# A change to a kernel

A Trainium2 kernel in Tile for eight cores. Each change is traced through the code before it is run; then its result is given, and at the end why.

## The inputs

From the reference program:

~~~python
kernel_name = 'mk_xattn_ffn_d1_seqx_r4_5dd2bf'
~~~

The reference program's inputs, by name, type and shape, before any split over the cores:

~~~text
x: bfloat16 [4, 1024, 256]
ctx_1024: bfloat16 [4, 154, 256]
L0_xattn_Wq: bfloat16 [256, 256]
L0_xattn_bq: bfloat16 [256]
L0_xattn_Wk: bfloat16 [256, 256]
L0_xattn_bk: bfloat16 [256]
L0_xattn_Wv: bfloat16 [256, 256]
L0_xattn_bv: bfloat16 [256]
L0_xattn_Wo: bfloat16 [256, 256]
L0_xattn_bo: bfloat16 [256]
L0_ffn_router_w: bfloat16 [256, 8]
L0_ffn_router_b: bfloat16 [8]
L0_ffn_expert_up: bfloat16 [8, 1024, 256]
L0_ffn_expert_down: bfloat16 [8, 256, 1024]
~~~

## The kernel

This version passes the check below.

~~~python
from concourse import bass, mybir
from concourse.replica_groups import CoreAddress, get_dma_mask_from_physical, logical_to_physical_core_id
BF = mybir.dt.bfloat16
F32 = mybir.dt.float32
F16 = mybir.dt.float16
I32 = mybir.dt.int32
U32 = mybir.dt.uint32
ACTF = mybir.ActivationFunctionType
ALU = mybir.AluOpType
AX = mybir.AxisListType
ENG = mybir.EngineType
GROUP = [list(range(8))]
T, D, H, S, E = 512, 256, 16, 154, 8
HT = 256
NS = 512
EPS = 1e-5
CORES = ("core_a", "core_b", "hbm")
def input_shard_spec():
    return {
        "x": (("core_a", "core_b"), "hbm", None),
        "ctx_1024": (("core_a", "core_b"), None, None),
        "L0_ffn_expert_up": (None, CORES, None),
        "L0_ffn_expert_down": (None, None, CORES),
    }
def kernel(tc, ins, outs):
    nc = tc.nc
    out = outs[0]
    V, A, P, G = nc.vector, nc.scalar, nc.tensor, nc.gpsimd
    with tc.sbuf_pool(name="sb", bufs=1) as sb, tc.psum_pool(name="ps", bufs=1) as ps:
        def b1(shape, dt, name):
            return ps.tile(shape, dt, tag="b1", bufs=4, name=name)
        def b2(shape, dt, name):
            return ps.tile(shape, dt, tag="b2", bufs=2, name=name)
        wall = sb.tile([128, 4, 8, 2, 512], BF, name="wall")
        obig = sb.tile([128, 8, 4, D], BF, name="obig")
        with tc.collective(replica_groups=GROUP, shared_outs=[wall[:], obig[:]], sems=7) as cc:
            with tc.manual_schedule(engines={ENG.PE, ENG.Activation, ENG.DVE, ENG.Pool, ENG.SP}):
                body(tc, nc, ins, out, V, A, P, G, sb, b1, b2, wall, obig, cc)
def body(tc, nc, ins, out, V, A, P, G, sb, b1, b2, wall, obig, cc):
    x = sb.tile([128, 4, D], BF, name="x")
    w4 = sb.tile([128, 4, 2, D], BF, name="w4")
    ctx = sb.tile([77, 2, D], BF, name="ctx")
    up = sb.tile([128, 8, D], BF, name="up")
    dn = sb.tile([128, 8, 2, 128], BF, name="dn")
    rows = sb.tile([128, 4, D], BF, name="rows")
    rw = sb.tile([128, 2, E], BF, name="rw")
    rb = sb.tile([128, E], BF, name="rb")
    ident = sb.tile([128, 128], BF, name="ident")
    ones = sb.tile([128, 128], BF, name="ones")
    avg = sb.tile([128, 128], BF, name="avg")
    m8 = sb.tile([128, 8], BF, name="m8")
    m2 = sb.tile([128, 4], BF, name="m2")
    tri = sb.tile([128, 128], BF, name="tri")
    warm = sb.tile([128, 512], BF, name="warm")
    iota = sb.tile([128, NS], F16, name="iota")
    e8 = sb.tile([128, E], F32, name="e8")
    cmin = sb.tile([1, 2, E], F32, name="cmin")
    epst = sb.tile([128, 1], F32, name="epst")
    nhalf = sb.tile([128, 2], F32, name="nhalf")
    econst = sb.tile([128, 1], F32, name="econst")
    cT = sb.tile([128, 2, S], BF, name="cT")
    ct4 = sb.tile([128, 2, 4, 32], BF, name="ct4")
    kT = sb.tile([128, 2, 160], BF, name="kT")
    va = sb.tile([128, H, 17], BF, name="va")
    vt = sb.tile([128, 4, 4, 17], BF, name="vt")
    yes = [sb.tile([128, 2, HT], BF, name="ye%d" % i) for i in range(2)]
    xgs = [sb.tile([128, 2, 768], BF, name="xg%d" % h) for h in range(2)]
    xv = ins["x"][0].rearrange("(n p) d -> p n d", p=128)
    upv = ins["L0_ffn_expert_up"].rearrange("e p d -> p e d")
    dnv = ins["L0_ffn_expert_down"].rearrange("e (p t) f -> p e t f", t=2)
    def load_w(eng, i, nm):
        eng.dma_start(out=w4[:, i], in_=ins["L0_xattn_" + nm].rearrange("(t p) d -> p t d", p=128))
    V.memset(rb[:], 0.0)
    nc.sync.dma_start(out=x[:, 0:2], in_=xv[:, 0:2])
    nc.scalar.dma_start(out=ctx[:], in_=ins["ctx_1024"][0].rearrange("(p t) d -> p t d", t=2))
    load_w(nc.scalar, 0, "Wk")
    load_w(nc.sync, 2, "Wq")
    nc.sync.dma_start(out=up[:, 0:4], in_=upv[:, 0:4])
    nc.sync.dma_start(out=dn[:, 0:4], in_=dnv[:, 0:4])
    load_w(nc.sync, 1, "Wv")
    nc.sync.dma_start(out=x[:, 2:4], in_=xv[:, 2:4])
    nc.sync.dma_start(out=up[:, 4:8], in_=upv[:, 4:8])
    nc.sync.dma_start(out=dn[:, 4:8], in_=dnv[:, 4:8])
    load_w(nc.sync, 3, "Wo")
    nc.sync.dma_start(out=rw[:], in_=ins["L0_ffn_router_w"].rearrange("(t p) e -> p t e", p=128))
    nc.sync.dma_start(out=rb[0:1], in_=ins["L0_ffn_router_b"].rearrange("(o d) -> o d", o=1))
    A.preload_act_table_set("natural_log_exp_and_others")
    V.memset(rows[:], 0.0)
    V.memset(ones[:], 1.0)
    V.memset(avg[:], 1.0 / 128)
    V.memset(warm[:], 0.0)
    V.memset(ident[:], 1.0)
    V.memset(m8[:], 1.0)
    V.memset(m2[:], 1.0)
    V.memset(tri[:], 1.0)
    V.memset(epst[:], EPS)
    V.memset(nhalf[:], -0.5)
    V.memset(econst[:], 2.718281828459045)
    V.memset(cmin[:, 0], 1.0)
    V.memset(cmin[:, 1], 0.0)
    V.memset(kT[:], 0.0)
    V.memset(ct4[:], 0.0)
    V.memset(va[:, :, 16:17], 1.0)
    for i, nm in ((1, "bk"), (0, "bq"), (2, "bv"), (3, "bo")):
        G.dma_start(out=rows[0:1, i], in_=ins["L0_xattn_" + nm].rearrange("(o d) -> o d", o=1))
        if i == 0:
            G.affine_select(out=ident[:], in_=ident[:], compare_op=ALU.is_equal, fill=0.0, base=0,
                            pattern=[[-1, 128]], channel_multiplier=1)
    G.affine_select(out=m8[:], in_=m8[:], compare_op=ALU.is_ge, fill=0.0, base=0,
                    pattern=[[-16, 8]], channel_multiplier=1)
    G.affine_select(out=m8[:], in_=m8[:], compare_op=ALU.is_ge, fill=0.0, base=15,
                    pattern=[[16, 8]], channel_multiplier=-1)
    G.affine_select(out=m2[:], in_=m2[:], compare_op=ALU.is_ge, fill=0.0, base=0,
                    pattern=[[-32, 4]], channel_multiplier=1)
    G.affine_select(out=m2[:], in_=m2[:], compare_op=ALU.is_ge, fill=0.0, base=25,
                    pattern=[[32, 4]], channel_multiplier=-1)
    G.affine_select(out=tri[:], in_=tri[:], compare_op=ALU.is_gt, fill=0.0, base=0,
                    pattern=[[1, 128]], channel_multiplier=-1)
    G.iota(iota[:], pattern=[[1, NS]], base=0, channel_multiplier=0, allow_small_or_imprecise_dtypes=True)
    G.iota(e8[:], pattern=[[1, E]], base=0, channel_multiplier=0, allow_small_or_imprecise_dtypes=True)
    G.tensor_copy(out=vt[:, :, :, 16], in_=m2[:, None, :].to_broadcast([128, 4, 4]))
    def pads():
        for tl in xgs:
            G.memset(tl[:, :, NS:768], 0.0)
        for tl in yes:
            G.memset(tl[:], 0.0)
    wT = sb.tile([128, 4, 2, D], BF, name="wT")
    bcol = sb.tile([128, 4], F32, name="bcol")
    bob = sb.tile([128, 2, 128], BF, name="bob")
    km = sb.tile([128, 2, 8, 128], BF, name="km")
    kt = sb.tile([128, 2, 8, 32], BF, name="kt")
    xT = sb.tile([128, 4, 2, 128], BF, name="xT")
    qT = sb.tile([128, 2, T], BF, name="qT")
    x1 = sb.tile([128, 4, D], F32, name="x1")
    xb = sb.tile([128, 4, D], BF, name="xb")
    lg = sb.tile([128, 4, E], F32, name="lg")
    ob = sb.tile([128, 4, D], BF, name="ob")
    wmine = sb.tile([128, 4, 2, 512], BF, name="wmine")
    hs = [{"ks": (2 * h, 2 * h + 1), "h": h} for h in range(2)]
    def tl(h, shape, dt, nm):
        t_ = sb.tile(shape, dt, name="%s%d" % (nm, h))
        hs[h][nm] = t_
        return t_
    def weight_T(i, copy, ps=b1):
        pt = ps([128, 2, D], BF, "pt")
        for di in range(2):
            for do in range(2):
                P.transpose(pt[:, di, do * 128:(do + 1) * 128], w4[:, i, do, di * 128:(di + 1) * 128], ident[:])
        copy(out=wT[:, i], in_=pt[:])
    def bias_cols(i, dst, copy=V.tensor_copy, wide=None):
        pb = b1([128, 2], F32, "pb")
        for t in range(2):
            P.matmul(pb[:, t:t + 1], lhsT=rows[:, i, t * 128:(t + 1) * 128], rhs=ones[:, 0:1], start=True, stop=True)
        copy(out=dst, in_=pb[:, :, None].to_broadcast([128, 2, wide]) if wide else pb[:])
    def ln_stats(h, src, nm):
        st, mv = tl(h, [128, 2, 6], F32, nm + "st"), tl(h, [128, 2, 2], F32, nm)
        for i, k in enumerate(hs[h]["ks"]):
            V.bn_stats(out=st[:, i], in_=src[:, k])
        for i in range(2):
            V.bn_aggr(out=mv[:, i], in_=st[:, i])
    def rstd1(h):
        rs = tl(h, [128, 2], F32, "rs1")
        if h == 0:
            A.activation(out=rs[:], in_=hs[h]["l1"][:, :, 1], func=ACTF.Ln, bias=epst[:])
            A.activation(out=rs[:], in_=rs[:], func=ACTF.Exp, scale=-0.5)
        else:
            G.tensor_scalar(out=rs[:], in0=hs[h]["l1"][:, :, 1], scalar1=EPS, scalar2=None, op0=ALU.add)
            G.tensor_tensor(out=rs[:], in0=rs[:], in1=nhalf[:], op=ALU.pow)
    def normal(h, eng, src, dst, mv, rs):
        for i, k in enumerate(hs[h]["ks"]):
            eng.tensor_scalar(out=dst[:, k], in0=src[:, k], scalar1=mv[:, i, 0:1], scalar2=rs[:, i:i + 1],
                              op0=ALU.subtract, op1=ALU.mult)
    xn = sb.tile([128, 4, D], BF, name="xn")
    def xn_T(h, copy):
        xnT = tl(h, [128, 2, HT], BF, "xnT")
        pt = b1([128, 2, HT], BF, "pt")
        for i, k in enumerate(hs[h]["ks"]):
            for d in range(2):
                P.transpose(pt[:, d, i * 128:(i + 1) * 128], xn[:, k, d * 128:(d + 1) * 128], ident[:])
        copy(out=xnT[:], in_=pt[:])
    def q_mm(h):
        pq = hs[h]["pq"] = b1([128, 2, HT], F32, "pq")
        for t in range(2):
            for d in range(2):
                P.matmul(pq[:, t], lhsT=wT[:, 2, d, t * 128:(t + 1) * 128], rhs=hs[h]["xnT"][:, d],
                         start=d == 0, stop=d == 1)
    def q_out(h, t, act):
        qs = slice(h * HT, (h + 1) * HT)
        pq = hs[h]["pq"][:, t]
        if act:
            A.activation(out=qT[:, t, qs], in_=pq, func=ACTF.Identity, bias=bcol[:, t:t + 1])
        else:
            V.tensor_scalar(out=qT[:, t, qs], in0=pq, scalar1=bcol[:, t:t + 1], scalar2=None, op0=ALU.add)
    def mask_keys(eng, t, g):
        hsl = slice(4 * g, 4 * g + 4)
        eng.tensor_tensor(out=km[:, t, hsl], in0=kT[:, t, None, 0:128].to_broadcast([128, 4, 128]),
                          in1=m8[:, hsl, None].to_broadcast([128, 4, 128]), op=ALU.mult)
    def mask_tail(eng, t):
        eng.tensor_tensor(out=kt[:, t], in0=kT[:, t, None, 128:160].to_broadcast([128, 8, 32]),
                          in1=m8[:, :, None].to_broadcast([128, 8, 32]), op=ALU.mult)
    def chunk_T(c, copy, ps=b1):
        pt = ps([128, 2, 512], BF, "pt")
        for j in range(2):
            e = 2 * c + j
            for b in range(2):
                P.transpose(pt[:, j, b * 128:(b + 1) * 128], up[:, e, b * 128:(b + 1) * 128], ident[:])
                P.transpose(pt[:, j, 256 + b * 128:384 + b * 128], dn[:, e, b], ident[:])
        hs[0]["chunk"] = pt
        if copy:
            chunk_out(c, copy)
    def chunk_out(c, copy):
        copy(out=wmine[:, c], in_=hs[0]["chunk"][:])
    def chunk_send(c):
        inc = cc.remote_dma_broadcast_einops(
            wall[:, c].rearrange("p r e f -> p r (e f)"), wmine[:, c].rearrange("p e f -> p (e f)"),
            remote_sem=cc.sems[c], repeat="R p f -> S p R f")
        cc.wait_inc(cc.sems[c], inc, acquire=[wall[:, c]])
    def raw_T(h, copy):
        pt = b1([128, 2, 2, 128], BF, "pt")
        for i in range(2):
            for d in range(2):
                P.transpose(pt[:, i, d], x[:, 2 * h + i, d * 128:(d + 1) * 128], ident[:])
        copy(out=xT[:, 2 * h:2 * h + 2], in_=pt[:])
    def values():
        pv = b1([128, 2, D], F32, "pv")
        for i in range(2):
            for d in range(2):
                P.matmul(pv[:, i], lhsT=cT[:, d, 0:128] if i == 0 else ct4[:, d].rearrange("p a b -> p (a b)"),
                         rhs=wT[:, 1, d], start=d == 0, stop=False)
            P.matmul(pv[:, i], lhsT=ones[:], rhs=rows[:, 2], start=False, stop=True)
        V.tensor_copy(out=va[:, :, 0:16], in_=pv[:, 0].rearrange("p (h d) -> p h d", h=H))
        V.tensor_tensor(out=vt[:, :, :, 0:16], in0=pv[:, 1].rearrange("p (g h d) -> p g h d", g=4, h=4),
                        in1=m2[:, None, :, None].to_broadcast([128, 4, 4, 16]), op=ALU.mult)
    def score_pre(h):
        hs[h]["psc"] = b2([128, 4, HT], F32, "psc")
        return hs[h]["psc"][:, 0:2].rearrange("p a b -> p (a b)")
    def score(h, u, now=True):
        psc = hs[h].pop("psc", None) or b2([128, 4, HT], F32, "psc")
        for j in range(4):
            if u < 4:
                t = u // 2
                lhsT = km[:, t, (4 * u + j) % 8]
            else:
                t = j // 2
                lhsT = kt[:, t, 4 * (j % 2):4 * (j % 2) + 4].rearrange("p a b -> p (a b)")
            P.matmul(psc[:, j], lhsT=lhsT, rhs=qT[:, t, h * HT:(h + 1) * HT], start=True, stop=True)
        hs[h]["psc", u] = psc
        if now:
            score_exp(h, u)
    def score_exp(h, u):
        psc = hs[h]["psc", u]
        pe = sb.tile([128, 4, HT], BF, tag="pe", bufs=5, name="pe")
        A.activation(out=pe[:], in_=psc[:], func=ACTF.Exp, scale=0.25)
        hs[h]["pe", u] = pe
    def attend(h, u, pavs=None, lhs=None, tiles=(0, 1)):
        if "pav" not in hs[h]:
            hs[h]["pav"] = [b1([128, H, 17], F32, "pav%d" % k) for k in range(2)]
        for k in range(2):
            for j in range(4):
                if u < 4:
                    o, rhs = hs[h]["pav"][k][:, 4 * u + j, :], va[:, 4 * u + j, :]
                else:
                    o, rhs = hs[h]["pav"][k][:, 4 * j:4 * j + 4, :], vt[:, j]
                P.matmul(o, lhsT=hs[h]["pe", u][:, j, k * 128:(k + 1) * 128], rhs=rhs, start=u == 0 and j == 0,
                         stop=(u == 4 and j == 3), skip_group_check=True)
    def norm_sums(h, k):
        if k == 0:
            tl(h, [128, 2, H], F32, "rl")
        V.reciprocal(out=hs[h]["rl"][:, k], in_=hs[h]["pav"][k][:, :, 16])
    def sum_check(h):
        rc, ok = tl(h, [128, 2, H], F32, "rc"), tl(h, [128, 2, H], BF, "ok")
        V.tensor_scalar(out=rc[:], in0=hs[h]["rl"][:], scalar1=1e-20, scalar2=1e20, op0=ALU.max, op1=ALU.min)
        V.tensor_tensor(out=ok[:], in0=rc[:], in1=hs[h]["rl"][:], op=ALU.is_equal)
    def sum_flag(h):
        pf = b1([128, 2 * H], F32, "pf")
        P.matmul(pf[:], lhsT=ones[:], rhs=hs[h]["ok"][:].rearrange("p k h -> p (k h)"), start=True, stop=True)
        fl = tl(h, [1, 1], I32, "fl")
        with nc.allow_low_precision(reason="a count of at most 4096 is exact"):
            V.tensor_reduce(out=fl[:], in_=pf[0:1], axis=AX.X, op=ALU.add)
    def unless_safe(h, gelu):
        good = nc.values_load(hs[h]["fl"][:], engines=[ENG.PE, ENG.Activation, ENG.DVE], min_val=0,
                              max_val=256 * H, skip_runtime_bounds_check_because="a count of at most 4096 rows")
        with tc.If(good < 256 * H, preferred_fallthrough_block=False):
            if gelu:
                A.preload_act_table_set("natural_log_exp_and_others")
            for i in range(2):
                attend_max(h, i)
                post_pre(h, i)
                post_mm(h, i)
            for i in range(2):
                post_stats(h, i)
            post_aggr(h)
            A.activation(out=hs[h]["rs2"][:], in_=hs[h]["l2"][:, :, 1], func=ACTF.Ln, bias=epst[:])
            A.activation(out=hs[h]["rs2"][:], in_=hs[h]["rs2"][:], func=ACTF.Exp, scale=-0.5)
            post_copy(h, V.tensor_copy)
            if gelu:
                A.preload_act_table_set("gelu_and_others")
    def attend_max(h, i):
        tok = slice((2 * h + i) * 128, (2 * h + i + 1) * 128)
        for c in range(2):
            for g in range(2):
                pm = b1([128, 4, 128], F32, "pm")
                P.matmul(pm[:], lhsT=qT[:, c, tok], rhs=km[:, c, 4 * g:4 * g + 4], start=True, stop=True)
                A.copy(out=sm[:, 4 * g:4 * g + 4, 0:128], in_=pm[:])
            pm = b1([128, 8, 32], F32, "pm")
            P.matmul(pm[:], lhsT=qT[:, c, tok], rhs=kt[:, c], start=True, stop=True)
            A.copy(out=sm[:, :, 128:S], in_=pm[:, :, 0:26])
            V.tensor_reduce(out=mx[:], in_=sm[:], axis=AX.X, op=ALU.max)
            V.tensor_tensor(out=sm[:], in0=sm[:], in1=mx[:, :, None].to_broadcast([128, 8, S]), op=ALU.subtract)
            V.memset(et[:], 0.0)
            A.activation(out=em[:], in_=sm[:, :, 0:128], func=ACTF.Exp, scale=0.25)
            A.activation(out=et[:, :, 0:26], in_=sm[:, :, 128:S], func=ACTF.Exp, scale=0.25)
            pT = b1([128, 8, 128], BF, "pm")
            for j in range(8):
                P.transpose(pT[:, j], em[:, j], ident[:])
            V.tensor_copy(out=eT[:, 0:8], in_=pT[:])
            pT = b1([128, 2, 128], BF, "pm")
            for j in range(2):
                P.transpose(pT[:, j], et[:, 4 * j:4 * j + 4].rearrange("p a b -> p (a b)"), ident[:])
            V.tensor_copy(out=eT[:, 8:10], in_=pT[:])
            pa = b1([128, 8, 17], F32, "pm")
            for j in range(8):
                P.matmul(pa[:, j], lhsT=eT[:, j], rhs=va[:, 8 * c + j], start=j == 0, stop=False, skip_group_check=True)
            for j in range(2):
                P.matmul(pa[:, 4 * j:4 * j + 4], lhsT=eT[:, 8 + j], rhs=vt[:, 2 * c + j], start=False, stop=j == 1,
                         skip_group_check=True)
            V.reciprocal(out=mx[:], in_=pa[:, :, 16])
            V.tensor_tensor(out=hs[h]["ao"][:, i, 8 * c:8 * c + 8], in0=pa[:, :, 0:16],
                            in1=mx[:, :, None].to_broadcast([128, 8, 16]), op=ALU.mult)
        av = hs[h]["ao"][:, i].rearrange("p h d -> p (h d)")
        pT = b1([128, 2, 128], BF, "pm")
        for d in range(2):
            P.transpose(pT[:, d], av[:, d * 128:(d + 1) * 128], ident[:])
        V.tensor_copy(out=hs[h]["aT"][:, i], in_=pT[:])
    sm = sb.tile([128, 8, S], F32, name="sm")
    mx = sb.tile([128, 8], F32, name="mx")
    em = sb.tile([128, 8, 128], BF, name="em")
    et = sb.tile([128, 8, 32], BF, name="et")
    eT = sb.tile([128, 10, 128], BF, name="eT")
    def attn_out(h, k):
        if k == 0:
            tl(h, [128, 2, H, 16], BF, "ao")
        V.tensor_tensor(out=hs[h]["ao"][:, k], in0=hs[h]["pav"][k][:, :, 0:16],
                        in1=hs[h]["rl"][:, k, :, None].to_broadcast([128, H, 16]), op=ALU.mult)
    def attn_T(h, i, copy, ps=b1):
        pt = ps([128, 2, 128], BF, "pt")
        if i == 0:
            tl(h, [128, 2, 2, 128], BF, "aT")
        av = hs[h]["ao"][:, i].rearrange("p h d -> p (h d)")
        for d in range(2):
            P.transpose(pt[:, d], av[:, d * 128:(d + 1) * 128], ident[:])
        copy(out=hs[h]["aT"][:, i], in_=pt[:])
    rw2 = sb.tile([128, 2, 2, E], BF, name="rw2")
    mw2 = sb.tile([128, 3, 2, E], BF, name="mw2")
    rbb = sb.tile([128, E], F32, name="rbb")
    def split(dst, src, shape, nm):
        hi32 = sb.tile(shape, F32, name=nm)
        G.tensor_copy(out=dst[0], in_=src)
        G.tensor_copy(out=hi32[:], in_=dst[0])
        G.tensor_tensor(out=dst[1], in0=src, in1=hi32[:], op=ALU.subtract)
    def router_weights1():
        pr = b1([128, 2, E], F32, "pr")
        for d in range(2):
            P.matmul(pr[:, 0], lhsT=ones[:], rhs=rw[:, d], start=d == 0, stop=d == 1)
        P.matmul(pr[:, 1], lhsT=ones[:], rhs=rb[:], start=True, stop=True)
        rwc = sb.tile([128, 2, E], F32, name="rwc")
        for d in range(2):
            V.scalar_tensor_tensor(out=rwc[:, d], in0=pr[:, 0], scalar=-1.0 / D, in1=rw[:, d],
                                   op0=ALU.mult, op1=ALU.add)
        V.tensor_copy(out=rbb[:], in_=pr[:, 1])
        split((rw2[:, :, 0], rw2[:, :, 1]), rwc[:], [128, 2, E], "rwh")
    def router_weights2():
        pr = b1([128, 3, E], F32, "pr")
        for i in range(2):
            for o in range(2):
                for w in range(2):
                    P.matmul(pr[:, i], lhsT=w4[:, 3, o, i * 128:(i + 1) * 128], rhs=rw2[:, o, w],
                             start=o + w == 0, stop=o + w == 2)
        for o in range(2):
            for w in range(2):
                P.matmul(pr[:, 2], lhsT=bob[:, o], rhs=rw2[:, o, w], start=o + w == 0, stop=o + w == 2)
        mw = sb.tile([128, 3, E], F32, name="mw")
        A.copy(out=mw[:], in_=pr[:])
        split((mw2[:, :, 0], mw2[:, :, 1]), mw[:], [128, 3, E], "mwh")
    def post_pre(h, i):
        if ("po", i) not in hs[h]:
            hs[h]["po", i] = b1([128, D], F32, "po")
        po = hs[h]["po", i]
        P.matmul(po[:], lhsT=ones[:], rhs=rows[:, 3], start=True, stop=False)
        P.matmul(po[:], lhsT=ident[:], rhs=x[:, 2 * h + i], start=False, stop=False)
    def post_mm(h, i):
        po = hs[h]["po", i]
        for d in range(2):
            P.matmul(po[:], lhsT=hs[h]["aT"][:, i, d], rhs=wT[:, 3, d], start=False, stop=d == 1)
    def post_stats(h, i):
        if "l2" not in hs[h]:
            tl(h, [128, 2, 6], F32, "l2st")
            tl(h, [128, 2, 2], F32, "l2")
        V.bn_stats(out=hs[h]["l2st"][:, i], in_=hs[h]["po", i][:])
    def post_aggr(h):
        for i in range(2):
            V.bn_aggr(out=hs[h]["l2"][:, i], in_=hs[h]["l2st"][:, i])
    def post_copy(h, copy):
        for i in range(2):
            copy(out=x1[:, 2 * h + i], in_=hs[h]["po", i][:])
    def post_logits(h):
        if "pl" not in hs[h]:
            hs[h]["pl"] = b1([128, 2, E], F32, "pl")
        pl = hs[h]["pl"]
        for i, k in enumerate(hs[h]["ks"]):
            ops = [(avg[:], mw2[:, 2, w]) for w in range(2)]
            ops += [(xT[:, k, d], rw2[:, d, w]) for d in range(2) for w in range(2)]
            ops += [(hs[h]["aT"][:, i, d], mw2[:, d, w]) for d in range(2) for w in range(2)]
            for n, (l, r) in enumerate(ops):
                P.matmul(pl[:, i], lhsT=l, rhs=r, start=n == 0, stop=n == len(ops) - 1)
    def rstd2(h):
        mv, ve, rs = hs[h]["l2"], tl(h, [128, 2], F32, "ve"), tl(h, [128, 2], F32, "rs2")
        V.tensor_scalar(out=ve[:], in0=mv[:, :, 1], scalar1=EPS, scalar2=None, op0=ALU.add)
        G.tensor_tensor(out=rs[:], in0=ve[:], in1=nhalf[:], op=ALU.pow)
    def normal2(h):
        if h == 0:
            normal(h, G, x1, xb, hs[h]["l2"], hs[h]["rs2"])
            return
        mv, rs, nb = hs[h]["l2"], hs[h]["rs2"], tl(h, [128, 2], F32, "nb")
        V.scalar_tensor_tensor(out=nb[:], in0=mv[:, :, 0], scalar=-1.0, in1=rs[:], op0=ALU.mult, op1=ALU.mult)
        for i, k in enumerate(hs[h]["ks"]):
            A.activation(out=xb[:, k], in_=x1[:, k], func=ACTF.Identity, bias=nb[:, i:i + 1], scale=rs[:, i:i + 1])
    def route(h):
        for i, k in enumerate(hs[h]["ks"]):
            V.scalar_tensor_tensor(out=lg[:, k], in0=hs[h]["pl"][:, i], scalar=hs[h]["rs2"][:, i:i + 1], in1=rbb[:],
                                   op0=ALU.mult, op1=ALU.add)
        srt, idx = tl(h, [128, 2, 8], F32, "srt"), tl(h, [128, 2, 8], U32, "idx")
        for i, k in enumerate(hs[h]["ks"]):
            V.max(out=srt[:, i], in_=lg[:, k])
        for i, k in enumerate(hs[h]["ks"]):
            V.max_index(out=idx[:, i], in_max=srt[:, i], in_values=lg[:, k])
        idf = tl(h, [128, 2, 2], F32, "idf")
        V.tensor_copy(out=idf[:], in_=idx[:, :, 0:2])
        cm = tl(h, [128, 2, 2, 2, E], F32, "cm")
        for w, op in enumerate((ALU.is_equal, ALU.is_gt)):
            V.tensor_tensor(out=cm[:, w], in0=e8[:, None, None, :].to_broadcast([128, 2, 2, E]),
                            in1=idf[:, :, :, None].to_broadcast([128, 2, 2, E]), op=op)
        mk = tl(h, [128, 2, 2, E], BF, "mk")
        V.tensor_tensor(out=mk[:].rearrange("p k w e -> p w k e"), in0=cm[:, :, :, 0], in1=cm[:, :, :, 1], op=ALU.add)
    def route_mm(h):
        mk = hs[h]["mk"]
        pp = hs[h]["pp"] = b1([128, 4, E], F32, "pp")
        P.matmul(pp[:, 2:4], lhsT=ones[:], rhs=mk[:, 0], start=True, stop=False)
        P.matmul(pp[:, 2:4], lhsT=ones[:], rhs=mk[:, 1], start=False, stop=True)
        for k in range(2):
            P.matmul(pp[:, k], lhsT=tri[:], rhs=mk[:, k, 0], start=True, stop=False)
            if k:
                P.matmul(pp[:, k], lhsT=ones[:], rhs=mk[:, 0, 0], start=False, stop=False)
            for k2 in range(2):
                P.matmul(pp[:, k], lhsT=ones[:], rhs=mk[:, k2, 1], start=False, stop=k2 == 1)
    def slots(h):
        pp, cm = hs[h]["pp"], hs[h]["cm"]
        cnt = tl(h, [1, 2, E], I32, "cnt")
        V.tensor_tensor(out=cnt[:], in0=pp[0:1, 2:4], in1=cmin[:], op=ALU.max)
        sp, sl = tl(h, [128, 2, 2, E], F32, "sp"), tl(h, [128, 2, 2], F32, "sl")
        V.tensor_tensor(out=sp[:], in0=cm[:, 0], in1=pp[:, 0:2, None, :].to_broadcast([128, 2, 2, E]), op=ALU.mult)
        V.tensor_reduce(out=sl[:], in_=sp[:], axis=AX.X, op=ALU.add)
    def one_hots(h, b):
        oh = tl(h, [128, 2, 2, 256], BF, "oh%d" % b)
        for k in range(2):
            for j in range(2):
                V.tensor_scalar(out=oh[:, k, j], in0=iota[:, b * 256:(b + 1) * 256],
                                scalar1=hs[h]["sl"][:, k, j:j + 1], scalar2=None, op0=ALU.is_equal)
    def fill(tile_, n):
        for _ in range(n):
            P.matmul(tile_, lhsT=warm[:, 0:128], rhs=warm[:], start=True, stop=True)
    def gather_pre(h, b, nfill=0):
        pg = hs[h]["pg", b] = b1([128, 2, 256], F32, "pg")
        fill(pg[:].rearrange("p a b -> p (a b)"), nfill)
    def gather(h, b, copy):
        pg = hs[h]["pg", b]
        for d in range(2):
            for i, k in enumerate(hs[h]["ks"]):
                for j in range(2):
                    P.matmul(pg[:, d], lhsT=xb[:, k, d * 128:(d + 1) * 128],
                             rhs=hs[h]["oh%d" % b][:, i, j], start=i + j == 0, stop=i + j == 2)
        bs = slice(b * 256, (b + 1) * 256)
        copy(out=xgs[h][:, :, bs], in_=pg[:])
    def choice_exp(h):
        ex, srt = tl(h, [128, 2, 8], F32, "ex"), hs[h]["srt"]
        G.tensor_tensor(out=ex[:], in0=srt[:], in1=srt[:, :, 0:1].to_broadcast([128, 2, 8]), op=ALU.subtract)
        if h == 0:
            A.activation(out=ex[:], in_=ex[:], func=ACTF.Exp)
            return
        G.tensor_tensor(out=ex[:], in0=econst[:, None, :].to_broadcast([128, 2, 8]), in1=ex[:], op=ALU.pow)
    def choice_weights(h):
        ex, w1, dg = hs[h]["ex"], tl(h, [128, 2], F32, "w1"), tl(h, [128, 2, 128], BF, "dg")
        V.tensor_reduce(out=w1[:], in_=ex[:], axis=AX.X, op=ALU.add)
        V.reciprocal(out=w1[:], in_=w1[:])
        for k in range(2):
            V.tensor_scalar(out=dg[:, k], in0=ident[:], scalar1=ex[:, k, 1:2], scalar2=None, op0=ALU.mult)
        tl(h, [128, 4, HT], BF, "ow")
    def slot_weights(h, b, copy):
        pw = b1([128, 2, HT], F32, "pw")
        for b2_ in range(2):
            bs = slice(b2_ * 128, (b2_ + 1) * 128)
            for k in range(2):
                o = pw[:, b2_, k * 128:(k + 1) * 128]
                P.matmul(o, lhsT=hs[h]["oh%d" % b][:, k, 0, bs], rhs=ident[:], start=True, stop=False)
                P.matmul(o, lhsT=hs[h]["oh%d" % b][:, k, 1, bs], rhs=hs[h]["dg"][:, k], start=False, stop=True)
        copy(out=hs[h]["ow"][:, 2 * b:2 * b + 2], in_=pw[:])
    why = "counts and offsets of at most 512 one-hot slots"
    def load4(h, w, engine, q):
        _, v = nc.values_load_multi_w_load_instructions(
            hs[h]["cnt"][:, w, 4 * q:4 * q + 4], engines=[engine], min_val=1 - w, max_val=HT * (1 + w),
            skip_runtime_bounds_check_because=why)
        return list(v)
    def shapes(h, eng, kind, key, pattern):
        regs = [eng.shape_register(8 * h + e) for e in range(E)]
        for q in range(2):
            n = load4(h, 0, kind, q)
            eng.move_shape(regs[4 * q:4 * q + 4], [[(1, i)] + pattern for i in n])
        hs[h][key] = regs
    def sizes_pe(h):
        shapes(h, P, ENG.PE, "rp", [])
    def sizes_act(h):
        shapes(h, A, ENG.Activation, "ra", [(HT, 4)])
    def sizes_dve(h):
        shapes(h, V, ENG.DVE, "rv", [(HT, 2)])
        hs[h]["offv"] = load4(h, 1, ENG.DVE, 0) + load4(h, 1, ENG.DVE, 1)
        tl(h, [128, 2, 768], BF, "yT")
    def sizes_pool(h):
        hs[h]["offg"] = load4(h, 1, ENG.Pool, 0) + load4(h, 1, ENG.Pool, 1)
    def fetch(h, e):
        if e == 0:
            hs[h]["xe", 0] = xgs[h][:, :, 0:HT]
            return
        xe = sb.tile([128, 2, HT], BF, tag="xe", bufs=4, name="xe")
        G.tensor_copy(out=xe[:], in_=xgs[h][:, :, bass.ds(hs[h]["offg"][e], HT)])
        hs[h]["xe", e] = xe
    def up_(h, e):
        hh = sb.tile([128, 8, HT], BF, tag="hh", bufs=2, name="hh")
        hs[h]["hh", e] = hh
        rp, ra, xe = hs[h]["rp"][e], hs[h]["ra"][e], hs[h]["xe", e]
        for g in range(2):
            ph = b2([128, 4, HT], F32, "ph")
            for r in range(4):
                for d in range(2):
                    P.matmul(ph[:, r].shape_from_register(rp),
                             lhsT=wall[:, e // 2, 4 * g + r, e % 2, d * 128:(d + 1) * 128],
                             rhs=xe[:, d].shape_from_register(rp), start=d == 0, stop=d == 1)
            A.activation(out=hh[:, 4 * g:4 * g + 4].shape_from_register(ra), in_=ph[:].shape_from_register(ra),
                         func=ACTF.Gelu)
    def down_(h, e):
        rp, rv, hh = hs[h]["rp"][e], hs[h]["rv"][e], hs[h]["hh", e]
        py = b1([128, 2, HT], F32, "py")
        for t in range(2):
            for r in range(8):
                P.matmul(py[:, t].shape_from_register(rp),
                         lhsT=wall[:, e // 2, r, e % 2, 256 + t * 128:384 + t * 128],
                         rhs=hh[:, r].shape_from_register(rp), start=r == 0, stop=r == 7)
        ye = yes[e % 2]
        V.tensor_copy(out=ye[:].shape_from_register(rv), in_=py[:].shape_from_register(rv))
        V.tensor_copy(out=hs[h]["yT"][:, :, bass.ds(hs[h]["offv"][e], HT)], in_=ye[:])
    def combine_T(h):
        ys = tl(h, [128, 4, D], BF, "ys")
        yv = ys[:].rearrange("p b (q t) -> p b t q", t=2)
        for g in range(2):
            pt = b1([128, 2, 2, 128], BF, "pt")
            for b in range(2):
                for d in range(2):
                    P.transpose(pt[:, b, d], hs[h]["yT"][:, d, (2 * g + b) * 128:(2 * g + b + 1) * 128], ident[:])
            (V.tensor_copy, A.copy)[g](out=yv[:, 2 * g:2 * g + 2], in_=pt[:])
    def combine_mm(h):
        ys = hs[h]["ys"]
        for i in range(2):
            k = 2 * h + i
            pz = b1([128, D], F32, "pz")
            for b in range(4):
                P.matmul(pz[:], lhsT=hs[h]["ow"][:, b, i * 128:(i + 1) * 128], rhs=ys[:, b], start=b == 0, stop=b == 3)
            V.scalar_tensor_tensor(out=ob[:, k], in0=pz[:], scalar=hs[h]["w1"][:, i:i + 1], in1=x1[:, k],
                                   op0=ALU.mult, op1=ALU.add)
    ov = out.rearrange("b (g k p) d -> p (b g) k d", g=2, p=128)
    def send(ks, sem):
        inc = cc.remote_dma_broadcast_einops(
            obig[:, :, ks].rearrange("p r k d -> p r (k d)"), ob[:, ks].rearrange("p k d -> p (k d)"),
            remote_sem=sem, repeat="R p f -> S p R f")
        cc.wait_inc(sem, inc, acquire=[obig[:, :, ks]])
        for k in range(ks.start, ks.stop):
            nc.sync.dma_start(out=ov[:, :, k], in_=obig[:, :, k])
    def send_root(pieces):
        def phys(arm, r):
            return logical_to_physical_core_id(arm.logical - arm.logical % 8 + r, arm.node_id_4)
        for arm in tc.SwitchCoreId([ENG.Pool, ENG.SP], n=256):
            rank, root = arm.logical % 8, phys(arm, 0)
            if rank:
                to = CoreAddress.from_physical(root)
                for k, sem in pieces:
                    cc.remote_dma(obig[:, rank, k], ob[:, k], remote_sem=sem, pid=to.pnc, routing_id=to.rid,
                                  dma_engine_mask=get_dma_mask_from_physical(phys(arm, rank), root))
            else:
                inc = sum(get_dma_mask_from_physical(phys(arm, r), root).bit_count() for r in range(1, 8))
                for k, sem in pieces:
                    cc.wait_inc(sem, inc, acquire=[obig[:, 1:8, k]])
                    nc.sync.dma_start(out=ov[:, 0, k], in_=ob[:, k])
                    nc.sync.dma_start(out=ov[:, 1:8, k], in_=obig[:, 1:8, k])
    wu = b1([128, 512], F32, "wu")
    fill(wu[:], 5)
    ln_stats(0, x, "l1")
    rstd1(0)
    pt = b1([128, 2, 2, 80], BF, "pt")
    for d in range(2):
        for t in range(2):
            P.transpose(pt[:, d, t, 0:77], ctx[:, t, d * 128:(d + 1) * 128], ident[0:77, 0:77])
    V.tensor_copy(out=cT[:].rearrange("p d (t k) -> p d t k", t=2), in_=pt[:, :, :, 0:77])
    G.tensor_copy(out=ct4[:, :, :, 0:26], in_=cT[:, :, None, 128:154].to_broadcast([128, 2, 4, 26]))
    raw_T(0, A.copy)
    weight_T(0, A.copy)
    normal(0, V, x, xn, hs[0]["l1"], hs[0]["rs1"])
    weight_T(2, V.tensor_copy)
    xn_T(0, V.tensor_copy)
    bias_cols(1, bcol[:, 2:4])
    pks = []
    for t in range(2):
        pk = b1([128, S], F32, "pk")
        pks.append(pk)
        for d in range(2):
            P.matmul(pk[:], lhsT=wT[:, 0, d, t * 128:(t + 1) * 128], rhs=cT[:, d], start=d == 0, stop=d == 1)
    V.tensor_scalar(out=kT[:, 0, 0:S], in0=pks[0][:], scalar1=bcol[:, 2:3], scalar2=None, op0=ALU.add)
    A.activation(out=kT[:, 1, 0:S], in_=pks[1][:], func=ACTF.Identity, bias=bcol[:, 3:4])
    bias_cols(0, bcol[:, 0:2])
    q_mm(0)
    mask_keys(V, 0, 0)
    q_out(0, 0, True)
    mask_keys(G, 1, 0)
    mask_keys(V, 0, 1)
    sc = score_pre(0)
    fill(sc, 2)
    score(0, 0)
    q_out(0, 1, False)
    weight_T(1, V.tensor_copy)
    score(0, 1)
    chunk_T(0, V.tensor_copy)
    mask_keys(G, 1, 1)
    mask_tail(G, 1)
    mask_tail(G, 0)
    chunk_send(0)
    ln_stats(1, x, "l1")
    score(0, 2)
    values()
    rstd1(1)
    score(0, 3)
    score(0, 4)
    router_weights1()
    bias_cols(3, bob[:], A.copy, 128)
    chunk_T(1, V.tensor_copy)
    chunk_send(1)
    pads()
    normal(1, V, x, xn, hs[1]["l1"], hs[1]["rs1"])
    attend(0, 0)
    attend(0, 1)
    attend(0, 2)
    attend(0, 3)
    weight_T(3, A.copy, b2)
    attend(0, 4)
    xn_T(1, A.copy)
    for k in range(2):
        norm_sums(0, k)
        attn_out(0, k)
    attn_T(0, 0, V.tensor_copy, b2)
    post_pre(0, 0)
    q_mm(1)
    attn_T(0, 1, V.tensor_copy, b2)
    q_out(1, 0, True)
    q_out(1, 1, True)
    sum_check(0)
    router_weights2()
    post_mm(0, 0)
    post_stats(0, 0)
    post_pre(0, 1)
    post_mm(0, 1)
    sum_flag(0)
    post_stats(0, 1)
    post_copy(0, A.copy)
    score(1, 0, False)
    post_aggr(0)
    rstd2(0)
    unless_safe(0, False)
    post_logits(0)
    score_exp(1, 0)
    normal2(0)
    score(1, 1)
    attend(1, 0)
    score(1, 2)
    chunk_T(2, None)
    route(0)
    chunk_out(2, V.tensor_copy)
    chunk_send(2)
    attend(1, 1)
    score(1, 3)
    route_mm(0)
    slots(0)
    one_hots(0, 0)
    attend(1, 2)
    choice_exp(0)
    score(1, 4)
    A.preload_act_table_set("gelu_and_others")
    attend(1, 3)
    sizes_act(0)
    sizes_pool(0)
    one_hots(0, 1)
    gather_pre(0, 0)
    gather(0, 0, V.tensor_copy)
    sizes_pe(0)
    gather_pre(0, 1)
    gather(0, 1, A.copy)
    attend(1, 4)
    for e in range(5):
        fetch(0, e)
    sizes_dve(0)
    for k in range(2):
        norm_sums(1, k)
        attn_out(1, k)
    sum_check(1)
    order = [(0, e) for e in range(8)] + [(1, e) for e in range(8)]
    def after(n):
        if n == 0:
            chunk_T(3, V.tensor_copy)
            chunk_send(3)
            raw_T(1, A.copy)
        if n == 1:
            sum_flag(1)
            attn_T(1, 0, V.tensor_copy)
            attn_T(1, 1, V.tensor_copy)
            for i in range(2):
                post_pre(1, i)
            fetch(0, 5)
        if n == 2:
            for i in range(2):
                post_mm(1, i)
                post_stats(1, i)
            post_aggr(1)
            rstd2(1)
            post_copy(1, V.tensor_copy)
            fetch(0, 6)
        if n == 3:
            unless_safe(1, True)
            post_logits(1)
            fetch(0, 7)
            route(1)
        if n == 4:
            normal2(1)
            route_mm(1)
            slots(1)
            one_hots(1, 0)
            one_hots(1, 1)
            choice_exp(1)
        if n == 6:
            gather_pre(1, 0)
            gather(1, 0, A.copy)
            gather_pre(1, 1)
            gather(1, 1, V.tensor_copy)
        if n == 7:
            sizes_pe(1)
            sizes_act(1)
            sizes_pool(1)
            sizes_dve(1)
            for e in range(4):
                fetch(1, e)
            choice_weights(0)
        if n == 8:
            slot_weights(0, 0, V.tensor_copy)
            slot_weights(0, 1, A.copy)
            fetch(1, 4)
        if n == 9:
            combine_T(0)
            fetch(1, 5)
        if n == 10:
            combine_mm(0)
            send(slice(0, 2), cc.sems[4])
            fetch(1, 6)
            choice_weights(1)
        if n == 11:
            slot_weights(1, 0, V.tensor_copy)
            fetch(1, 7)
        if n == 12:
            slot_weights(1, 1, V.tensor_copy)
    for n in range(len(order) + 1):
        if n < len(order):
            up_(*order[n])
        if n:
            down_(*order[n - 1])
        after(n)
    combine_T(1)
    combine_mm(1)
    send_root(((2, cc.sems[5]), (3, cc.sems[6])))
~~~

## The check

Each version is built for the chip and then run in the instruction-level simulator with its race detector on. The run must end, and the outputs must be finite and agree with the reference within bounds. A version can fail by a data race, a semaphore race, a deadlock, NaN or inf, wrong values, a read of memory that it has not written, or a refusal by the build. The simulator fills memory that was never written with NaN and refuses most reads of bytes that still belong to an earlier tile. Tile gives a tile its slot at its first write; tiles of one tag take their slots in the order in which the code first writes them, while other ready work may be reordered; a deadlock over slots is found when the kernel is built.

## Change 1, to the kernel above

~~~diff
--- before.py
+++ after.py
@@ -56,6 +56,7 @@
     e8 = sb.tile([128, E], F32, name="e8")
     cmin = sb.tile([1, 2, E], F32, name="cmin")
     epst = sb.tile([128, 1], F32, name="epst")
+    shift = sb.tile([128, 1], F32, name="shift")
     nhalf = sb.tile([128, 2], F32, name="nhalf")
     econst = sb.tile([128, 1], F32, name="econst")
     cT = sb.tile([128, 2, S], BF, name="cT")
@@ -94,6 +95,7 @@
     V.memset(m2[:], 1.0)
     V.memset(tri[:], 1.0)
     V.memset(epst[:], EPS)
+    V.memset(shift[:], -30.0)
     V.memset(nhalf[:], -0.5)
     V.memset(econst[:], 2.718281828459045)
     V.memset(cmin[:, 0], 1.0)
@@ -250,7 +252,7 @@
     def score_exp(h, u):
         psc = hs[h]["psc", u]
         pe = sb.tile([128, 4, HT], BF, tag="pe", bufs=5, name="pe")
-        A.activation(out=pe[:], in_=psc[:], func=ACTF.Exp, scale=0.25)
+        A.activation(out=pe[:], in_=psc[:], func=ACTF.Exp, bias=shift[:], scale=0.25)
         hs[h]["pe", u] = pe
     def attend(h, u, pavs=None, lhs=None, tiles=(0, 1)):
         if "pav" not in hs[h]:
@@ -269,7 +271,7 @@
         V.reciprocal(out=hs[h]["rl"][:, k], in_=hs[h]["pav"][k][:, :, 16])
     def sum_check(h):
         rc, ok = tl(h, [128, 2, H], F32, "rc"), tl(h, [128, 2, H], BF, "ok")
-        V.tensor_scalar(out=rc[:], in0=hs[h]["rl"][:], scalar1=1e-20, scalar2=1e20, op0=ALU.max, op1=ALU.min)
+        V.tensor_scalar(out=rc[:], in0=hs[h]["rl"][:], scalar1=1e-20, scalar2=1e30, op0=ALU.max, op1=ALU.min)
         V.tensor_tensor(out=ok[:], in0=rc[:], in1=hs[h]["rl"][:], op=ALU.is_equal)
     def sum_flag(h):
         pf = b1([128, 2 * H], F32, "pf")
@@ -384,25 +386,29 @@
         split((mw2[:, :, 0], mw2[:, :, 1]), mw[:], [128, 3, E], "mwh")
     def post_pre(h, i):
         if ("po", i) not in hs[h]:
-            hs[h]["po", i] = b1([128, D], F32, "po")
+            if h:
+                po = b1([128, 2, D], F32, "po")
+                hs[h]["po", 0], hs[h]["po", 1] = po[:, 0], po[:, 1]
+            else:
+                hs[h]["po", i] = b1([128, D], F32, "po")[:]
         po = hs[h]["po", i]
-        P.matmul(po[:], lhsT=ones[:], rhs=rows[:, 3], start=True, stop=False)
-        P.matmul(po[:], lhsT=ident[:], rhs=x[:, 2 * h + i], start=False, stop=False)
+        P.matmul(po, lhsT=ones[:], rhs=rows[:, 3], start=True, stop=False)
+        P.matmul(po, lhsT=ident[:], rhs=x[:, 2 * h + i], start=False, stop=False)
     def post_mm(h, i):
         po = hs[h]["po", i]
         for d in range(2):
-            P.matmul(po[:], lhsT=hs[h]["aT"][:, i, d], rhs=wT[:, 3, d], start=False, stop=d == 1)
+            P.matmul(po, lhsT=hs[h]["aT"][:, i, d], rhs=wT[:, 3, d], start=False, stop=d == 1)
     def post_stats(h, i):
         if "l2" not in hs[h]:
             tl(h, [128, 2, 6], F32, "l2st")
             tl(h, [128, 2, 2], F32, "l2")
-        V.bn_stats(out=hs[h]["l2st"][:, i], in_=hs[h]["po", i][:])
+        V.bn_stats(out=hs[h]["l2st"][:, i], in_=hs[h]["po", i])
     def post_aggr(h):
         for i in range(2):
             V.bn_aggr(out=hs[h]["l2"][:, i], in_=hs[h]["l2st"][:, i])
     def post_copy(h, copy):
         for i in range(2):
-            copy(out=x1[:, 2 * h + i], in_=hs[h]["po", i][:])
+            copy(out=x1[:, 2 * h + i], in_=hs[h]["po", i])
     def post_logits(h):
         if "pl" not in hs[h]:
             hs[h]["pl"] = b1([128, 2, E], F32, "pl")
@@ -546,17 +552,22 @@
                              rhs=xe[:, d].shape_from_register(rp), start=d == 0, stop=d == 1)
             A.activation(out=hh[:, 4 * g:4 * g + 4].shape_from_register(ra), in_=ph[:].shape_from_register(ra),
                          func=ACTF.Gelu)
-    def down_(h, e):
-        rp, rv, hh = hs[h]["rp"][e], hs[h]["rv"][e], hs[h]["hh", e]
-        py = b1([128, 2, HT], F32, "py")
+    def down_mm(h, e, last=False):
+        rp, hh = hs[h]["rp"][e], hs[h]["hh", e]
+        py = hs[h]["py", e] = b1([128, 2, HT], F32, "py")
         for t in range(2):
+            if last:
+                P.matmul(py[:, t], lhsT=warm[:, 0:128], rhs=warm[:, 0:HT], start=True, stop=False, skip_group_check=True)
             for r in range(8):
                 P.matmul(py[:, t].shape_from_register(rp),
                          lhsT=wall[:, e // 2, r, e % 2, 256 + t * 128:384 + t * 128],
-                         rhs=hh[:, r].shape_from_register(rp), start=r == 0, stop=r == 7)
-        ye = yes[e % 2]
-        V.tensor_copy(out=ye[:].shape_from_register(rv), in_=py[:].shape_from_register(rv))
-        V.tensor_copy(out=hs[h]["yT"][:, :, bass.ds(hs[h]["offv"][e], HT)], in_=ye[:])
+                         rhs=hh[:, r].shape_from_register(rp), start=r == 0 and not last, stop=r == 7,
+                         skip_group_check=last)
+    def down_out(h, e, last=False):
+        rv, ye, py = hs[h]["rv"][e], yes[e % 2], hs[h]["py", e]
+        if not last:
+            V.tensor_copy(out=ye[:].shape_from_register(rv), in_=py[:].shape_from_register(rv))
+        V.tensor_copy(out=hs[h]["yT"][:, :, bass.ds(hs[h]["offv"][e], HT)], in_=py[:] if last else ye[:])
     def combine_T(h):
         ys = tl(h, [128, 4, D], BF, "ys")
         yv = ys[:].rearrange("p b (q t) -> p b t q", t=2)
@@ -596,8 +607,9 @@
             else:
                 inc = sum(get_dma_mask_from_physical(phys(arm, r), root).bit_count() for r in range(1, 8))
                 for k, sem in pieces:
+                    nc.sync.dma_start(out=ov[:, 0, k], in_=ob[:, k])
+                for k, sem in pieces:
                     cc.wait_inc(sem, inc, acquire=[obig[:, 1:8, k]])
-                    nc.sync.dma_start(out=ov[:, 0, k], in_=ob[:, k])
                     nc.sync.dma_start(out=ov[:, 1:8, k], in_=obig[:, 1:8, k])
     wu = b1([128, 512], F32, "wu")
     fill(wu[:], 5)
@@ -712,34 +724,33 @@
     attend(1, 4)
     for e in range(5):
         fetch(0, e)
-    sizes_dve(0)
     for k in range(2):
         norm_sums(1, k)
         attn_out(1, k)
     sum_check(1)
+    sizes_dve(0)
     order = [(0, e) for e in range(8)] + [(1, e) for e in range(8)]
     def after(n):
         if n == 0:
-            chunk_T(3, V.tensor_copy)
+            chunk_T(3, A.copy)
             chunk_send(3)
             raw_T(1, A.copy)
         if n == 1:
             sum_flag(1)
             attn_T(1, 0, V.tensor_copy)
             attn_T(1, 1, V.tensor_copy)
-            for i in range(2):
-                post_pre(1, i)
             fetch(0, 5)
         if n == 2:
             for i in range(2):
+                post_pre(1, i)
                 post_mm(1, i)
+            for i in range(2):
                 post_stats(1, i)
             post_aggr(1)
             rstd2(1)
-            post_copy(1, V.tensor_copy)
+            post_copy(1, A.copy)
             fetch(0, 6)
         if n == 3:
-            unless_safe(1, True)
             post_logits(1)
             fetch(0, 7)
             route(1)
@@ -749,24 +760,25 @@
             slots(1)
             one_hots(1, 0)
             one_hots(1, 1)
-            choice_exp(1)
+        if n == 5:
+            sizes_act(1)
+            sizes_dve(1)
+            choice_weights(0)
         if n == 6:
+            sizes_pe(1)
+            sizes_pool(1)
             gather_pre(1, 0)
             gather(1, 0, A.copy)
             gather_pre(1, 1)
             gather(1, 1, V.tensor_copy)
         if n == 7:
-            sizes_pe(1)
-            sizes_act(1)
-            sizes_pool(1)
-            sizes_dve(1)
             for e in range(4):
                 fetch(1, e)
-            choice_weights(0)
         if n == 8:
             slot_weights(0, 0, V.tensor_copy)
             slot_weights(0, 1, A.copy)
             fetch(1, 4)
+            choice_exp(1)
         if n == 9:
             combine_T(0)
             fetch(1, 5)
@@ -783,9 +795,13 @@
     for n in range(len(order) + 1):
         if n < len(order):
             up_(*order[n])
+        if n == 3:
+            unless_safe(1, True)
         if n:
-            down_(*order[n - 1])
+            down_mm(*order[n - 1], n == len(order))
+            down_out(*order[n - 1], n == len(order))
         after(n)
+    fill(b1([128, 512], F32, "wu")[:], 3)
     combine_T(1)
     combine_mm(1)
     send_root(((2, cc.sems[5]), (3, cc.sems[6])))
~~~

### Trace

1. The hunks, in order.
- New SBUF tile `shift` [128,1] F32, `V.memset` to -30, used as the bias of `score_exp`.
- `sum_check` raises its upper clamp from 1e20 to 1e30.
- `post_pre` for h=1 makes one `po` [128,2,D] in tag b1. The helpers take APs.
- `down_` splits into `down_mm` and `down_out`, with a `last` form that seeds `py` with zeros.
- `send_root` issues the root's own rows before the waits.
- `sizes_dve(0)` moves behind `sum_check(1)`.
- Chunk 3 and `post_copy(1)` go to `A.copy`. `post_pre(1,·)` moves from n=1 to n=2.
- `unless_safe(1)` moves ahead of the down stage of n=3.
- `choice_exp(1)` moves to n=8, `sizes_act(1)`, `sizes_dve(1)` and `choice_weights(0)` to n=5, `sizes_pe(1)` and `sizes_pool(1)` to n=6.
- Three filler matmuls go in before `combine_T(1)`.

2. Shift. `V.memset(shift[:], -30.0)` covers all 128 partitions and is written ahead of the first `score_exp`. The bias is a [128,1] F32 SBUF operand, the same form as `epst`. Does exp(0.25s-30) lose anything? e^-30 is about 9e-14, far inside the bf16 and fp32 exponent range. The ones column of `va` and `vt` sums the same shifted values, so the ratio is unchanged. With scores near zero the sum is about 154 x 9e-14 = 1.4e-11 and its reciprocal about 7e10, which lies between 1e-20 and 1e30. The old limit 1e20 would also have allowed that. A sum near underflow gives a reciprocal above 1e30, the clamp makes it unequal, and the If recomputes with the row maximum. The range check still does its job.

3. Merged `po`. Its size is 2 x 256 x 4 = 2048 bytes, one bank. Can the second group's `start=True` damage the first? The Trainium skill's PSUM page says that a first matmul clears the bits of the whole bank, not the data. At n=2 the loop runs `post_pre(1,0)`, `post_mm(1,0)` to its stop, then `post_pre(1,1)`, `post_mm(1,1)`. Group 0 is complete before group 1 clears its bits, and nothing accumulates into it later. In the If, the loop is again pre and mm for i=0 before i=1. The groups never interleave.

4. Bank sharing by engines on `po`. `post_stats` for both halves now follows both matmul groups, so DVE reads come after PE writes by dependency. `post_copy(1, A.copy)` reads the bank that DVE's `bn_stats` read. Could ACT and DVE collide? Tile orders pairs of two engines on one bank of one tensor, reads included, so the copy waits for the statistics. In the If, PE's rewriting of `po` comes after those reads through the same tracking.

5. Names in `post_pre`. For h=0, `b1(...)[:]` is stored as an AP, and for h=1 `po[:, 0]` and `po[:, 1]`. All of `post_mm`, `post_stats` and `post_copy` dropped their `[:]`. The If's calls find the keys present, since n=2 precedes n=3. Shapes stay [128,256].

6. Moved If. Order at n=3: `up_(0,3)`, the If, `down_mm(0,2)`, `down_out(0,2)`, then `post_logits(1)` and `route(1)`. `fl` is reduced at n=1. `l2`, `rs2`, `x1` and `aT` get their normal values by n=2 and their readers (`post_logits`, `route`, `normal2`) come after the If. Does the If starve of PSUM? `po` takes one b1 slot of four, and `py` for (0,2) is not yet written. The body has short-lived `pm` tiles. Tag hh holds (0,2) and (0,3) in two slots, and the If allocates none. `up_(0,4)` needs the slot of (0,2), which `down_mm(0,2)` frees first in PE order. The Gelus of `up_(0,3)` precede the table switch on ACT, and the body reloads the gelu set at its end.

7. Last down stage, (1,7). For t=0, a zero matmul over 256 columns with `start=True` writes zeros and sets the bits; eight register-shaped matmuls then add over n columns. For t=1, the zero matmul clears the bank's bits but keeps t=0's data, and group 0 has had its eighth matmul. `warm` was memset to 0.0 and nothing rewrites it. Columns n..255 of `py` are zero rather than unwritten, so `in_=py[:]` reads only written words. The copy is DVE, PSUM to bf16 SBUF, [128,2,256] on both sides. Does it reach out of bounds? The offset is at most 512, and 512+256 = 768, the width of `yT`.

For the middle trip (0,4): `last` is False, so start is r==0, and `ye` is written and copied as before. Columns at or beyond slot 512 are not read by `combine_T`, and the 512 choices (256 tokens x 2) fill the slots below.

8. Moved register loads. `slots(1)` writes `cnt` at n=4. ACT and DVE load it at n=5, PE and Pool at n=6, and the first users are `fetch(1,1)` at n=7 and `up_(1,0)` at n=8. Shape registers are 8h+e, so h=1 takes 8..15 while 0..7 still serve (0,5) to (0,7). At n=5 the DVE offsets of experts 5, 6 and 7 are still live beside the new eight, about 11 plus temporaries; the register limit is not given in the Trainium skill, and the growth is small. `yT1` is a separate tile from `yT0`. Could a load block its engine in a cycle? `cnt` needs `route_mm(1)` at n=4 on PE and `mk` from n=3; neither lies behind an n=5 instruction.

9. Moved exponent and weights. `choice_weights(0)` at n=5 reads `ex0`, made before the loop, and creates `ow0` before `slot_weights(0)` at n=8. `choice_exp(1)` at n=8 reads `srt1` from n=3 and precedes `choice_weights(1)` at n=10. It uses Pool pow for h=1, so no exp table is needed.

10. Chunk 3. ACT writes `wmine[:, 3]`, and `chunk_send(3)` reads it afterwards by tracked dependency. Its first use is expert 6. The ACT copy sits behind the Gelus of `up_(0,0)`, which need chunk 0 only. No cycle between cores forms.

11. `send_root`. Own rows go from `ob[:, k]` to `ov[:, 0, k]`, and the rest from `obig[:, 1:8, k]`; destinations are disjoint. Each wait keeps its own semaphore, 5 for k=2 and 6 for k=3, and its DMA follows it. No increment changes.

12. Filler. The `wu` tile takes a b1 slot after earlier tiles are released by DVE and ACT copies already issued; it is never read and rewrites no live data.

13. Weighing. The riskiest new access is the direct read `in_=py[:]` over all 512 words, closed by the zero matmul on each `py[:, t]` before the accumulation. Next is the two-group bank of `po`, closed by the loop that finishes `post_mm(1, 0)` before `post_pre(1, 1)`. Remaining doubt is DVE register pressure at n=5. The forecast is that the check passes.

Verdict before the run: it passes the check (chance of passing: 87 in 100).

### Result

The version passed the check.

## Why change 1 passed

A near version deadlocked:

~~~text
concourse.bass_interp.DeadlockException: Deadlock detected!
Tile pm_1232 (needed by I-1230, BassTileConditionalBlock from kernel.py::285) is waiting for a slot of tag 'b1' of pool 'ps' (bufs=4); only 3 of that tag's slots are held (by po_1121, po_1124, py_1208), but this control-flow block can't start until as many are free as its body uses.
If the tiles on a line above must be live at the same time, raise bufs= for their tag or give some of them another tag.
Core 0, ins I-1421, InstTensorCopy from kernel.py::565 deadlocked waiting for instruction I-1230, BassTileConditionalBlock from kernel.py::285 to start in instruction I-1421
[cut]
~~~

From that version to this one (the hunks that bear on the fault; one other is left out):

~~~diff
--- before.py
+++ after.py
@@ -387,17 +387,21 @@
     def post_pre(h, i):
         if ("po", i) not in hs[h]:
-            hs[h]["po", i] = b1([128, D], F32, "po")
+            if h:
+                po = b1([128, 2, D], F32, "po")
+                hs[h]["po", 0], hs[h]["po", 1] = po[:, 0], po[:, 1]
+            else:
+                hs[h]["po", i] = b1([128, D], F32, "po")[:]
         po = hs[h]["po", i]
-        P.matmul(po[:], lhsT=ones[:], rhs=rows[:, 3], start=True, stop=False)
-        P.matmul(po[:], lhsT=ident[:], rhs=x[:, 2 * h + i], start=False, stop=False)
+        P.matmul(po, lhsT=ones[:], rhs=rows[:, 3], start=True, stop=False)
+        P.matmul(po, lhsT=ident[:], rhs=x[:, 2 * h + i], start=False, stop=False)
     def post_mm(h, i):
         po = hs[h]["po", i]
         for d in range(2):
-            P.matmul(po[:], lhsT=hs[h]["aT"][:, i, d], rhs=wT[:, 3, d], start=False, stop=d == 1)
+            P.matmul(po, lhsT=hs[h]["aT"][:, i, d], rhs=wT[:, 3, d], start=False, stop=d == 1)
     def post_stats(h, i):
         if "l2" not in hs[h]:
             tl(h, [128, 2, 6], F32, "l2st")
             tl(h, [128, 2, 2], F32, "l2")
-        V.bn_stats(out=hs[h]["l2st"][:, i], in_=hs[h]["po", i][:])
+        V.bn_stats(out=hs[h]["l2st"][:, i], in_=hs[h]["po", i])
     def post_aggr(h):
         for i in range(2):
@@ -736,10 +740,10 @@
             attn_T(1, 0, V.tensor_copy)
             attn_T(1, 1, V.tensor_copy)
-            for i in range(2):
-                post_pre(1, i)
             fetch(0, 5)
         if n == 2:
             for i in range(2):
+                post_pre(1, i)
                 post_mm(1, i)
+            for i in range(2):
                 post_stats(1, i)
             post_aggr(1)
@@ -792,9 +796,8 @@
         if n < len(order):
             up_(*order[n])
-        if n:
-            down_mm(*order[n - 1], n == len(order))
         if n == 3:
             unless_safe(1, True)
         if n:
+            down_mm(*order[n - 1], n == len(order))
             down_out(*order[n - 1], n == len(order))
         after(n)
~~~

The likeliest break was the conditional block's demand on tag `b1` (bufs=4). The rule comes from the message: the block "can't start until as many are free as its body uses".

In the near version `down_mm` stood ahead of `unless_safe(1, True)`. At n=3 the held slots were po_1121, po_1124 and py_1208, so only one was free, and pm_1232 of the body could not be served. `py` is let go only by the copy in `down_out`, which follows the block; the message shows that copy, I-1421, waiting for I-1230 to start. Neither could move first.

Of the two edits, the move of the block ahead of `down_mm` breaks this cycle. `po = b1([128, 2, D], F32, "po")` puts both h=1 halves in one slot, and `unless_safe(1, True)` now precedes `down_mm`, so `py` of (0,2) is unwritten when the block starts. One slot is then held and three are free. The first kernel passed with its two `po` tiles live and two slots free at the block, so two were enough there, where both held tiles were the `po` tiles that the body itself uses. Either edit alone would leave two held; neither was run alone.

The merged `po` is one 2048-byte bank, whose bits a `start=True` clears (Trainium skill, PSUM page). The loop that runs `post_pre(1, i)` and `post_mm(1, i)` together finishes half 0 before half 1 starts.

The trace in hindsight. The forecast was right. Step 6 decided it: it asked whether the If starves and answered that "`po` takes one b1 slot of four, and `py` for (0,2) is not yet written". Both facts hold, and they are the ones the near version lacked. It did not count what the body needs against what is free: three free here, one in the near version. Step 13 ranked the `py[:]` read first, though the slots were the nearer danger. Step 3 rightly closed the shared bank. The pass settles the open doubt of step 8 about DVE registers as far as the build goes; no chip run is given.

To carry over. When a conditional block is moved among tiles of a shared tag, count the slots held at its start against what its body needs, and check that no slot of that tag which the body still needs is released only by an instruction placed after the block.
